# A change to a kernel

A Trainium2 kernel in Tile. Each change is traced through the code before it is run; then its result is given, and at the end why.

## The inputs

From the reference program:

~~~python
kernel_name = 'mk_recurrent_d1_jaxref_r4_cca3bb'
_drawn_inputs = setup_inputs
def setup_inputs(seed: int=0):
    np.random.seed(seed)
    _w = jnp.asarray
    def _L0_attn_setup():
        import jax, jax.numpy as jnp
        import numpy as np
        BATCH, SEQ, D_MODEL, N_HEADS, D_HEAD = (2, 512, 512, 16, 128)
        ATTN_SCALE = np.sqrt(D_HEAD).astype(np.float32)
        IGNORE = jnp.float32(-100000.0)
        key = jax.random.key(seed)
        ks = jax.random.split(key, 5)
        init = 1.0 / np.sqrt(D_MODEL)
        return {'x': jax.random.normal(ks[0], (BATCH, SEQ, D_MODEL), jnp.float32), 'W_Q': jax.random.normal(ks[1], (N_HEADS, D_MODEL, D_HEAD), jnp.float32) * init, 'W_K': jax.random.normal(ks[2], (N_HEADS, D_MODEL, D_HEAD), jnp.float32) * init, 'W_V': jax.random.normal(ks[3], (N_HEADS, D_MODEL, D_HEAD), jnp.float32) * init, 'W_O': jax.random.normal(ks[4], (N_HEADS, D_HEAD, D_MODEL), jnp.float32) * init, 'b_Q': jnp.zeros((N_HEADS, D_HEAD), jnp.float32), 'b_K': jnp.zeros((N_HEADS, D_HEAD), jnp.float32), 'b_V': jnp.zeros((N_HEADS, D_HEAD), jnp.float32), 'b_O': jnp.zeros((D_MODEL,), jnp.float32)}
    _L0_attn_in = _L0_attn_setup()
    def _L0_ffn_setup():
        import jax, jax.numpy as jnp
        import numpy as np
        HIDDEN = 512
        INTER = 1408
        B, S = (2, 512)
        def _ternary(key, shape):
            return jax.random.randint(key, shape, -1, 2).astype(jnp.float32)
        key = jax.random.key(seed)
        ks = jax.random.split(key, 7)
        x = jax.random.normal(ks[0], (B, S, HIDDEN), dtype=jnp.float32)
        gate_w = _ternary(ks[1], (INTER, HIDDEN))
        up_w = _ternary(ks[2], (INTER, HIDDEN))
        down_w = _ternary(ks[3], (HIDDEN, INTER))
        gate_s = jax.random.uniform(ks[4], (INTER,), minval=0.01, maxval=0.1, dtype=jnp.float32)
        up_s = jax.random.uniform(ks[5], (INTER,), minval=0.01, maxval=0.1, dtype=jnp.float32)
        down_s = jax.random.uniform(ks[6], (HIDDEN,), minval=0.01, maxval=0.1, dtype=jnp.float32)
        return {'x': x, 'gate_w': gate_w, 'up_w': up_w, 'down_w': down_w, 'gate_s': gate_s, 'up_s': up_s, 'down_s': down_s}
    _L0_ffn_in = _L0_ffn_setup()
    _d = {'L0_attn_x': _L0_attn_in['x'], 'L0_attn_W_Q': _L0_attn_in['W_Q'], 'L0_attn_W_K': _L0_attn_in['W_K'], 'L0_attn_W_V': _L0_attn_in['W_V'], 'L0_attn_W_O': _L0_attn_in['W_O'], 'L0_attn_b_Q': _L0_attn_in['b_Q'], 'L0_attn_b_K': _L0_attn_in['b_K'], 'L0_attn_b_V': _L0_attn_in['b_V'], 'L0_attn_b_O': _L0_attn_in['b_O'], 'L0_ffn_gate_w': _L0_ffn_in['gate_w'], 'L0_ffn_up_w': _L0_ffn_in['up_w'], 'L0_ffn_down_w': _L0_ffn_in['down_w'], 'L0_ffn_gate_s': _L0_ffn_in['gate_s'], 'L0_ffn_up_s': _L0_ffn_in['up_s'], 'L0_ffn_down_s': _L0_ffn_in['down_s']}
    _x0 = _d['L0_attn_x']
    _d['L0_attn_x'] = jax.random.normal(jax.random.fold_in(jax.random.key(seed), 1), (4, 512, 512), dtype=_x0.dtype)
    del _x0
    return _d
def setup_inputs(seed=0):
    import zlib
    import numpy as np
    out = dict(_drawn_inputs(seed))
    spreads = {'L0_attn_b_Q': (0.0, 0.315),
     'L0_attn_b_K': (0.0, 0.8),
     'L0_attn_b_V': (0.0, 0.1),
     'L0_attn_b_O': (0.0, 0.1)}
    factors = {}
    for name, (base, spread) in spreads.items():
        noise = np.random.default_rng([zlib.crc32(name.encode()), seed]).standard_normal(out[name].shape)
        drawn = base * np.exp(spread * noise) if base else spread * noise
        out[name] = jnp.asarray(drawn.astype(out[name].dtype))
    for name, factor in factors.items():
        out[name] = (out[name] * factor).astype(out[name].dtype)
    return out
~~~

## The kernel

This version passes the check below. Parts that the changes do not touch are left out, as marked.

~~~python
import math
from contextlib import ExitStack
import concourse.bass as bass
import concourse.tile as tile
from concourse import mybir
from concourse.bass import ts
from concourse.masks import make_causal_mask, make_identity
from concourse._compat import with_exitstack
F32 = mybir.dt.float32
F32R = mybir.dt.float32r
I32 = mybir.dt.int32
AF = mybir.ActivationFunctionType
ALU = mybir.AluOpType
AX = mybir.AxisListType
PSUM = bass.MemoryType.PSUM
P = 128
HG = 2
IGNORE = -100000.0
EPS = 1e-5
BIG = 3.0e38
WARM = 20
LINGER = 8
LOW_BITS = (1 << 12) - 1
class Split:
    def __init__(self, hi, lo):
        self.hi, self.lo = hi, lo
    def __getitem__(self, at):
        return Split(self.hi[at], self.lo[at])
    @property
    def hi32(self):
        return self.hi.bitcast(F32)
# ... lines 32 to 47 left out
):
    nc = tc.nc
    B, S, D = x.shape
    H, E = w_o.shape[0], w_o.shape[1]
    NF = gate_w.shape[0]
    ND = D // P
    NT = S // P
    NG = H // HG
    SCALE = 1.0 / math.sqrt(E)
    const = ctx.enter_context(tc.tile_pool(name="const", bufs=1))
    keep = ctx.enter_context(tc.tile_pool(name="keep", bufs=1))
    dram = ctx.enter_context(tc.tile_pool(name="dram", bufs=1, space=bass.MemoryType.DRAM))
    xnT = [
        Split(
            keep.tile([P, ND, S], F32R, name=f"xh{b}", tag=f"xh{b}"),
            keep.tile([P, ND, S], F32R, name=f"xl{b}", tag=f"xl{b}"),
# ... lines 64 to 66 left out
    acc_d = [
        [dram.tile([P, D], F32, name=f"acc{b}_{t}", tag=f"acc{b}_{t}") for t in range(NT)]
        for b in range(B)
    ]
    sum_d = [dram.tile([P, 2 * D], F32, name=f"sum{f}", tag=f"sum{f}") for f in range(NF)]
    def mm3(ps, a, b, first, last):
        nc.tensor.matmul(ps, a.hi, b.lo, start=first, stop=False)
        nc.tensor.matmul(ps, a.hi, b.hi, start=False, stop=False)
        nc.tensor.matmul(ps, a.lo, b.hi, start=False, stop=last)
    def mm3_all(ps, pairs):
        todo = [
            (getattr(a, i), getattr(b, k))
            for i, k in (("hi", "hi"), ("lo", "hi"), ("hi", "lo"))
            for a, b in pairs
        ]
        for n, (l, r) in enumerate(todo):
            nc.tensor.matmul(ps, l, r, start=n == 0, stop=n == len(todo) - 1)
            if side:
                side.pop(0)()
    side = []
    with ExitStack() as at:
        here = at.enter_context(tc.tile_pool(name="here", bufs=1))
        lnp = at.enter_context(tc.tile_pool(name="lnp", bufs=NT))
        small = at.enter_context(tc.tile_pool(name="small", bufs=8))
        rawp = at.enter_context(tc.tile_pool(name="rawp", bufs=4))
        wqkp = at.enter_context(tc.tile_pool(name="wqkp", bufs=2))
        wvop = at.enter_context(tc.tile_pool(name="wvop", bufs=1))
        qkp = at.enter_context(tc.tile_pool(name="qkp", bufs=1))
        vp = at.enter_context(tc.tile_pool(name="vp", bufs=2 * NT))
        pp = at.enter_context(tc.tile_pool(name="pp", bufs=1))
        zp = at.enter_context(tc.tile_pool(name="zp", bufs=HG + 1))
        ap = at.enter_context(tc.tile_pool(name="ap", bufs=4))
        ps_st = at.enter_context(tc.tile_pool(name="ps_st", bufs=3, space=PSUM))
        ps_mm = at.enter_context(tc.tile_pool(name="ps_mm", bufs=5, space=PSUM))
        x_in = {}
        def load_x(b, t):
            xt = lnp.tile([P, D], F32, name="xt", tag="xt")
            nc.sync.dma_start(out=xt, in_=x[b, ts(t, P), :])
            x_in[b, t] = xt
        here.tile([P, 40], F32, name="pad")
        ident = here.tile([P, P], F32, name="ident")
        mask = here.tile([P, S], F32, name="mask")
        eps = here.tile([P, 1], F32, name="eps")
        def load_const(pool, src, shape, name):
            t = pool.tile(shape, F32, name=name)
            nc.gpsimd.dma_start(out=t, in_=src)
            return t
        load_on = [nc.sync]
        def stage(src, name):
            r = rawp.tile([P, D], F32, name=name, tag="raw")
            load_on[0].dma_start(out=r, in_=src)
            return r
        def split_w(dst, raw):
            nc.scalar.copy(dst.hi, raw)
            return lambda on: on.tensor_tensor(dst.lo, raw, dst.hi32, ALU.subtract)
        def flat(s):
            return Split(s.hi.rearrange("p c e -> p (c e)"), s.lo.rearrange("p c e -> p (c e)"))
        def weight(pool, shape, name, tag):
            return Split(
                pool.tile(shape, F32R, name=name + "h", tag=tag + "h"),
                pool.tile(shape, F32R, name=name + "l", tag=tag + "l"),
            )
        wq, wk, wv, wo = {}, {}, {}, {}
        pending = []
        def split_pending(n, on=nc.gpsimd):
            lows = []
            for due, dst, raw in [p for p in pending if p[0] <= n]:
                lows.append(split_w(dst, raw))
                if on is not None:
                    lows[-1](on)
            pending[:] = [p for p in pending if p[0] > n]
            return lows
        def prepare(due, dst, src, name):
            pending.append((due, dst, stage(src, name)))
        def prepare_qk(h, due, due_k=None):
            for d, src, n, when in ((wq, w_q, "wq", due), (wk, w_k, "wk", due_k or due)):
                d[h] = weight(wqkp, [P, ND, E], f"{n}{h}", n)
                prepare(when, flat(d[h]), src[h].rearrange("p c e -> p (c e)"), f"{n}r{h}")
        def prepare_v(g, due):
            both = wvop.tile([P, 2, ND, HG * E], F32R, name=f"wv{g}", tag="wv")
            wv[g] = Split(both[:, 0], both[:, 1])
            wv[g].both = both
            half = ND // 2
            for i in range(2):
                c = slice(i * half, (i + 1) * half)
                src = w_v[g][:, c, :].rearrange("p c e -> p (c e)")
                prepare(due, flat(wv[g][:, c, :]), src, f"wvr{g}_{i}")
        def prepare_o(g, due):
            wo[g] = weight(wvop, [P, HG, D], f"wo{g}", "wo")
            for i in range(HG):
                prepare(due, wo[g][:, i, :], w_o[g * HG + i], f"wor{g}_{i}")
        xn_of, lo_of = {}, {}
        mv_of, ln_of = {}, {}
        def ln_stats(b, tt, only=None, mv=None):
            todo = list(enumerate(tt))
            if only is not None:
                todo = todo[only]
            if mv is None:
                mv = small.tile([P, len(tt), 2], F32, name="mv")
            for k, t in todo:
                st = small.tile([P, 6], F32, name="st")
                nc.vector.bn_stats(out=st, in_=x_in[b, t])
                nc.vector.bn_aggr(out=mv[:, k, :], in_=st)
            mv_of[b, tuple(tt)] = mv
            return mv
        def ln_sd(b, tt):
            mv = mv_of.pop((b, tuple(tt)))
            sd = small.tile([P, len(tt)], F32, name="sd")
            nc.scalar.activation(sd, mv[:, :, 1], AF.Sqrt, bias=eps)
            for k, t in enumerate(tt):
                ln_of[b, t] = mv[:, k, :], sd[:, k : k + 1]
        def table(func):
            nc.scalar.activation(small.tile([P, 1], F32, name="junk"), eps, func)
        def warm_up(n=WARM):
            junk = ps_st.tile([P, NT, P], F32, name="warm", tag="st")
            for k in range(n):
                nc.tensor.transpose(junk[:, k % NT, :], ident, ident)
        def ln_normalize(b, t):
            xt = x_in.pop((b, t))
            mv, sd = ln_of.pop((b, t))
            rstd = small.tile([P, 1], F32, name="rstd")
            nc.vector.reciprocal(rstd, sd)
            xn = lnp.tile([P, D], F32, name="xn")
            nc.vector.tensor_scalar(xn, xt, mv[:, 0:1], rstd, ALU.subtract, ALU.mult)
            xn_of[b, t] = xn
        def ln_transpose(b, t):
            for step in ln_transposes(b, t):
                step()
        def ln_transposes(b, t):
# ... lines 196 to 199 left out
            def step(c):
                if c == 0:
                    tr.append(pool.tile([P, ND, P], F32, name="tr", tag=tag))
                nc.tensor.transpose(tr[0][:, c, :], xn[:, ts(c, P)], ident)
                if c == ND - 1:
                    nc.scalar.copy(to.hi, tr[0])
                    lo_of[b, t] = lambda: nc.vector.tensor_tensor(
                        to.lo, tr[0], to.hi32, ALU.subtract
                    )
            return [lambda c=c: step(c) for c in range(ND)]
        def ln_low(b, t):
            lo_of.pop((b, t))()
        v_of, v_rest = {}, []
        def project_v(g, b, t):
            v = weight(vp, [P, HG * E], f"v{g}_{b}_{t}", "v")
            if g == 0:
                ps = ps_mm.tile([P, HG * E], F32, name="psv", tag="mm")
# ... lines 217 to 219 left out
            else:
                ps = ps_mm.tile([P, 2, HG * E], F32, name="psv", tag="mm")
# ... lines 222 to 230 left out
                if not v_rest:
                    v_rest.append(lnp.tile([P, D], F32, name="v_rest", tag="xn"))
# ... lines 233 to 237 left out
        def project(b, h, w, bias, name, parts=1):
            both = qkp.tile([P, 2, S], F32R, name=name, tag=name)
            q = Split(both[:, 0, :], both[:, 1, :])
            q.both = both
            for k in range(parts):
                at_ = ts(k, S // parts)
                ps = ps_mm.tile([P, S // parts], F32, name="ps" + name, tag="mm")
# ... lines 245 to 251 left out
        PACK = ((3,), (2,), (1, 0))
        Q = 32
        NQ = P // Q
        NS = NT * (NT + 1) // 2
        row = [t * (t + 1) // 2 * P for t in range(NT)]
        slot = [j * NT - j * (j - 1) // 2 for j in range(NT)]
        def softmax(qT, kT, between):
            p = pp.tile([P, NS * P], F32, name="p", tag="p")
            of = [p[:, row[t] : row[t] + (t + 1) * P] for t in range(NT)]
            nmax = {}
            for pack in PACK:
                sc = ps_st.tile([P, S], F32, name="sc", tag="st")
# ... lines 264 to 275 left out
                for t in pack:
                    n = (t + 1) * P
                    add = mask[:, S - n :]
                    if t == 0:
                        add = small.tile([P, P], F32, name="add", bufs=1)
                        nc.vector.tensor_tensor(add, two[:, P:], mask[:, S - P :], ALU.add)
                    nmax[t] = small.tile([P, 1], F32, name="nmax", bufs=8)
# ... lines 283 to 292 left out
            for pack in PACK:
                for t in pack:
                    tot = small.tile([P, 1], F32, name="tot", bufs=8)
                    rtot = small.tile([P, 1], F32, name="rtot", bufs=8)
# ... lines 297 to 304 left out
        def turn_p(of):
            sq = pp.tile([P, NQ, NS, Q], F32, name="sq", tag="sq")
# ... lines 307 to 318 left out
            by_query = dram.tile([NQ, Q, NQ, NS * Q], F32, name="turn", tag="turn", bufs=2)
# ... lines 320 to 323 left out
            raw = pp.tile([P, NQ, NS * Q], F32, name="ptr", tag="ptr", bufs=2)
# ... lines 325 to 329 left out
        def p_split():
            both = pp.tile([P, 2, NS, P], F32R, name="pt", tag="pt")
            pt = Split(both[:, 0], both[:, 1])
            pt.both = both
            return pt
# ... lines 335 to 339 left out
                def dst(part):
                    return part[:, :, k * Q : (k + half) * Q].rearrange(
                        "p s (b i) -> p b s i", i=Q
                    )
# ... lines 344 to 347 left out
        def transpose_p(of):
            pt = p_split()
            pairs = [(j, t) for j in range(NT) for t in range(j, NT)]
            for s0 in range(0, NS, NT):
                n = min(NT, NS - s0)
                tr = ps_st.tile([P, n, P], F32, name="trp", tag="st")
# ... lines 354 to 360 left out
        def attend(h, pt, vs, joined):
            z = ps_mm.tile([P, NT, P], F32, name="z", tag="mm")
# ... lines 363 to 373 left out
            if joined:
                z2 = ps_mm.tile([P, 2, P], F32, name="z2", tag="mm")
# ... lines 376 to 381 left out
            def leave(at_, src):
                nc.scalar.activation(zT.hi[:, at_], src, AF.Identity, bias=bias)
                nc.vector.scalar_tensor_tensor(
                    zT.lo[:, at_], src, bias, zT.hi32[:, at_], ALU.add, ALU.subtract
                )
# ... lines 387 to 390 left out
            rest = small.tile([P, 2, P], F32, name="rest", bufs=1)
# ... lines 392 to 397 left out
        def load_acc(g, b, t, a=None):
            if g > 0:
                if a is None:
                    a = ap.tile([P, D], F32, name="a", tag="a")
                nc.scalar.dma_start(out=a, in_=acc_d[b][t])
                acc_in[b, t] = a
        def project_out(g, b, t, zTs):
            ps = ps_mm.tile([P, D], F32, name="pso", tag="mm")
            for i in range(HG):
                mm3(ps, zTs[i][:, t, :], wo[g][:, i, :], i == 0, i == HG - 1)
            if g == 0:
                a = ap.tile([P, D], F32, name="a", tag="a")
                nc.vector.tensor_tensor(a, ps, bo_bc, ALU.add)
            else:
                a = acc_in.pop((b, t))
                nc.vector.tensor_tensor(a, ps, a, ALU.add)
            nc.sync.dma_start(out=acc_d[b][t], in_=a)
        def small_const():
            t = const.tile([P, 3 * H + 2 * NF], F32, name="consts")
            nc.scalar.dma_start(out=t, in_=consts)
            parts, at_ = [], 0
            for n in (H, H, H, NF, NF):
                parts.append(t[:, at_ : at_ + n])
                at_ += n
            return parts
        bits = here.tile([P, D], I32, name="bits")
        found = []
        def load_look(src, name):
            raw = lnp.tile([P, D], F32, name=name, tag="xt")
            nc.scalar.dma_start(out=raw, in_=src)
            return raw
        def look(*tiles):
            for t in tiles:
                nc.vector.tensor_tensor(bits, bits, t.bitcast(I32), ALU.bitwise_or)
        def chores():
            sums = [lnp.tile([P, D], F32, name=f"sums{k}", tag="xn") for k in range(2)]
# ... lines 434 to 461 left out
        def low_bits():
            nc.vector.tensor_single_scalar(bits, bits, LOW_BITS, ALU.bitwise_and)
            low = here.tile([P, 1], F32, name="low")
            nc.vector.tensor_reduce(low, bits, AX.X, ALU.max)
            return low
        def any_of(low):
            tot = ps_mm.tile([1, 1], F32, name="lows", tag="mm")
            nc.tensor.matmul(tot, low, ones, start=True, stop=True)
            got = const.tile([1, 1], I32, name="inexact")
            nc.vector.tensor_copy(got, tot)
            return got
        with tc.manual_schedule():
# ... lines 474 to 485 left out
            ones = here.tile([P, 1], F32, name="ones")
# ... lines 487 to 536 left out
            def attend_last(before, pt):
                g, b, i = before
                joined = B * HG < heads.index(before) < len(heads) - 3
                zs.setdefault((g, b), []).append(attend(g * HG + i, pt, v_of[g, b], joined))
            for n, (g, b, i) in enumerate(heads):
# ... lines 542 to 551 left out
                def fill(ks):
                    for t in ks:
                        if i == 0 and not (n == 0 and t < 2):
                            project_v(g, b, t)
                        if i == HG - 1 and prev is not None:
                            project_out(*prev, t, zs[prev])
                early = n < HG * HG or nxt is None
                norms = [lambda t=t: ln_normalize(b + 1, t) for t in range(NT)] if ln_next else []
                of = softmax(qT, kT, norms if n > 0 else [])
                if n > 0 and early:
# ... lines 562 to 596 left out
                if nxt is None:
                    a_last = wvop.tile([P, NT, D], F32, name="a_last", tag="wv")
# ... lines 599 to 619 left out
                if ln_next:
                    side.extend([lambda: None] * (2 * ND))
                    for t in range(NT):
                        side.extend(ln_transposes(b + 1, t))
                        side.append(lambda t=t: ln_low(b + 1, t))
                    fill(range(half, NT))
                    while side:
# ... lines 627 to 632 left out
                if not ln_next:
                    fill(range(half, NT))
                before = g, b, i
                if n == len(heads) - 4:
                    assert found
                    low = low_bits()
                if n == len(heads) - 3:
                    inexact = any_of(low)
            last = (NG - 1, B - 1)
            zs[last].append(attend(H - 1, pt, v_of[last], False))
            for t in range(NT):
                project_out(*last, t, zs[last])
            warm_up(LINGER)
    def silu_product(o, pd, c, a, xt):
        nc.vector.tensor_tensor(o[:, c], pd, ds_bc[:, c], ALU.mult)
        nc.scalar.activation(o[:, c], o[:, c], AF.Silu)
        nc.vector.tensor_tensor(o[:, c], o[:, c], a[:, c], ALU.mult)
        nc.vector.tensor_tensor(o[:, c], o[:, c], xt[:, c], ALU.add)
    def ffn_exact():
        with ExitStack() as ff:
            tp = ff.enter_context(tc.tile_pool(name="tp", bufs=1))
            fw = ff.enter_context(tc.tile_pool(name="fw", bufs=3))
            wdp = ff.enter_context(tc.tile_pool(name="wdp", bufs=1))
            hp = ff.enter_context(tc.tile_pool(name="hp", bufs=NF + 1))
            fp = ff.enter_context(tc.tile_pool(name="fp", bufs=2))
            fa = ff.enter_context(tc.tile_pool(name="fa", bufs=3))
            ps_x = ff.enter_context(tc.tile_pool(name="ps_x", bufs=3, space=PSUM))
            ps_y = ff.enter_context(tc.tile_pool(name="ps_y", bufs=1, space=PSUM))
            ps_z = ff.enter_context(tc.tile_pool(name="ps_z", bufs=2, space=PSUM))
            ps_d = ff.enter_context(tc.tile_pool(name="ps_d", bufs=2, space=PSUM))
            N2, D2 = S // 2, ND // 2
            PLAIN = (4, 1, 0, 0)
            blk = [
                [[xnT[b][:, k * D2 : (k + 1) * D2, ts(n, N2)] for n in range(2)] for k in range(2)]
                for b in range(B)
            ]
            first_t = Split(
                tp.tile([P, 3, D2, N2], F32R, name="th"), tp.tile([P, 3, D2, N2], F32R, name="tl")
            )
            t_of = {}
            def sums_of(b):
                (b11, b12), (b21, b22) = blk[b]
                if b < 2:
                    home = first_t
                else:
                    home = Split(
                        *(
                            part.rearrange("p c s -> p (c s)")[:, : 3 * D2 * N2].rearrange(
                                "p (k c s) -> p k c s", k=3, c=D2
                            )
                            for part in (xnT[b - 2].hi, xnT[b - 2].lo)
                        )
                    )
                t1, t2, t4 = (home[:, k] for k in range(3))
                t_of[b] = t1, t2, b12, t4
                p, q = (fp.tile([P, D2, N2], F32, name=n, tag=n, bufs=1) for n in ("tp", "tq"))
                dve = nc.vector.tensor_tensor
                def low(part):
                    return part.lo.bitcast(F32)
                steps = (
                    (p, b12.hi32, b11.hi32, ALU.subtract),
                    (q, low(b12), low(b11), ALU.subtract),
                    (p, p, q, ALU.add),
                    (t1, p),
                    (q, b22.hi32, p, ALU.subtract),
                    (q, q, low(b22), ALU.add),
                    (t1.lo, p, t1.hi32, ALU.subtract),
                    (t2, q),
                    (p, b21.hi32, q, ALU.subtract),
                    (p, p, low(b21), ALU.add),
                    (t2.lo, q, t2.hi32, ALU.subtract),
                    (t4, p),
                    (q, q, b11.hi32, ALU.subtract),
                    (q, q, low(b11), ALU.subtract),
                    (t4.lo, p, t4.hi32, ALU.subtract),
                    (b12, q),
                    (b12.lo, q, b12.hi32, ALU.subtract),
                )
                for o, *of in steps:
                    if len(of) == 1:
                        nc.scalar.copy(o.hi, *of)
                    else:
                        dve(o, *of)
                        yield
            wd, hid = {}, {}
            def load_down(k):
                wd[k] = wdp.tile([P, D], F32R, name=f"wd{k}", tag=f"wd{k}")
                nc.gpsimd.dma_start(out=wd[k], in_=down_w[k])
            def load(src, shape, tag, bufs=None):
                t = fw.tile(shape, F32R, name=tag, tag=tag, **({"bufs": bufs} if bufs else {}))
                nc.gpsimd.dma_start(out=t, in_=src)
                return t
            def product(ps, w, x_, more=False):
                todo = [
                    (w[:, c, :], part[:, c, :])
                    for part in (x_.hi, x_.lo)
                    for c in range(w.shape[1])
                ]
                for k, (l, r) in enumerate(todo):
                    nc.tensor.matmul(
                        ps, l, r, start=not more and k == 0, stop=k == len(todo) - 1,
                        skip_group_check=more,
                    )
            def leave_hid(b, hd):
                s = Split(
                    hp.tile([P, S], F32R, name="hh", tag="hh"),
                    hp.tile([P, S], F32R, name="hl", tag="hl"),
                )
                hid.setdefault(b, []).append(s)
                nc.scalar.copy(s.hi, hd)
                yield
                nc.vector.tensor_tensor(s.lo, hd, s.hi32, ALU.subtract)
            def times(o, up, f, sg):
                nc.vector.scalar_tensor_tensor(
                    o, up, us_sb[:, f : f + 1], sg, ALU.mult, ALU.mult
                )
            def silu(g, f):
                nc.scalar.activation(g, g, AF.Silu, scale=gs_sb[:, f : f + 1])
            def plain(b, f):
                g = load(gate_w[f], [P, ND, P], "wg")
                u1 = load(up_w[f][:, :D2], [P, D2, P], "wu1", 2)
                u2 = load(up_w[f][:, D2:], [P, D2, P], "wu2", 4)
                pg = ps_x.tile([P, S], F32, name="pg", tag="x")
                pu = ps_z.tile([P, S], F32, name="pu", tag="z")
                x_ = xnT[b]
                gated = []
                def gate():
                    product(pg, g, x_)
                    for k in range(2):
                        sg = fp.tile([P, N2], F32, name=f"sg{k}", tag=f"sg{k}")
                        nc.scalar.activation(
                            sg, pg[:, ts(k, N2)], AF.Silu, scale=gs_sb[:, f : f + 1]
                        )
                        gated.append(sg)
                def up():
                    product(pu, u1, x_[:, :D2, :])
                    product(pu, u2, x_[:, D2:, :], True)
                    hd = fp.tile([P, S], F32, name="hd")
                    for k in range(2):
                        times(hd[:, ts(k, N2)], pu[:, ts(k, N2)], f, gated[k])
                    for _ in leave_hid(b, hd):
                        pass
                return [(1, gate), (5, up)]
            def seven(b, f):
                (b11, _), (b21, b22) = blk[b]
                t1, t2, t3, t4 = t_of[b]
                g = load(gate_w[f], [P, ND, P], "wg")
                u2_ = load(up_w[f][:, D2:], [P, D2, P], "wu2", 4)
                s_ = load(sum_d[f][:, : 3 * D2 * P].rearrange("p (c i) -> p c i", i=P),
                          [P, 3 * D2, P], "ws")
                s4 = load(sum_d[f][:, 3 * D2 * P :].rearrange("p (c i) -> p c i", i=P),
                          [P, D2, P], "ws4", 4)
                s1, s2, s3 = (s_[:, k * D2 : (k + 1) * D2] for k in range(3))
                px = ps_x.tile([P, N2], F32, name="px", tag="x")
                pz = ps_z.tile([P, N2], F32, name="pz", tag="z")
                made = {}
                def temp(name):
                    made[name] = fp.tile(
                        [P, N2], F32, name=name, tag=name, bufs=1 if name in ("s1", "u3") else 2
                    )
                    return made[name]
                def plus(o, ps, t):
                    nc.vector.tensor_tensor(temp(o), ps, made[t], ALU.add)
                def at0():
                    product(px, g[:, :D2], b11)
                    nc.scalar.copy(temp("s1"), px)
                def at1():
                    py = ps_y.tile([P, N2], F32, name="py", tag="y")
                    product(py, g[:, D2:], b21)
                    plus("sg0", py, "s1")
                def at3():
                    product(px, s2, t2, True)
                    nc.scalar.copy(temp("u2"), px)
                    silu(made["sg0"], f)
                def at5():
                    product(pz, s1, t1)
                def at6():
                    product(px, s3, t3, True)
                    nc.scalar.copy(temp("u3"), px)
                def at8():
                    plus("c22", pz, "u3")
                def at9():
                    product(px, u2_, t4, True)
                    made["hd"] = fp.tile([P, S], F32, name="hd")
                def at10():
                    times(made["hd"][:, :N2], px, f, made["sg0"])
                def at11():
                    product(pz, s4, b22, True)
                    plus("sg1", pz, "u2")
                def at13():
                    silu(made["sg1"], f)
                def at14():
                    times(made["hd"][:, N2:], made["c22"], f, made["sg1"])
                    made["left"] = leave_hid(b, made["hd"])
                def at16():
                    next(made["left"])
                def at17():
                    next(made["left"], None)
                return [
                    (0, at0), (1, at1), (3, at3), (5, at5), (6, at6), (8, at8), (9, at9),
                    (10, at10), (11, at11), (13, at13), (14, at14), (16, at16), (17, at17),
                ]
            tail_in = {}
            def load_tail(b, t):
                a = fa.tile([P, D], F32, name="fa")
                nc.sync.dma_start(out=a, in_=acc_d[b][t])
                xt = fa.tile([P, D], F32, name="fx")
                nc.sync.dma_start(out=xt, in_=x[b, ts(t, P), :])
                tail_in[b, t] = a, xt
            class Down:
                def __init__(self, b, t, c=slice(0, D), store=nc.sync, o=None):
                    self.b, self.t, self.c, self.store = b, t, c, store
                    self.o = fp.tile([P, D], F32, name="o") if o is None else o
                    self.ps = ps_d.tile([P, c.stop - c.start], F32, name="pd", tag="pd")
                def add(self, ff_):
                    for f in ff_:
                        h_ = hid[self.b][f][:, ts(self.t, P)]
                        for part in (h_.hi, h_.lo):
                            nc.tensor.matmul(
                                self.ps, part, wd[f][:, self.c],
                                start=f == 0 and part is h_.hi,
                                stop=f == NF - 1 and part is h_.lo,
                            )
                    return self
                def leave(self, last=True):
                    a, xt = tail_in[self.b, self.t]
                    silu_product(self.o, self.ps, self.c, a, xt)
                    self.store.dma_start(
                        out=out[self.b, ts(self.t, P), self.c], in_=self.o[:, self.c]
                    )
            with tc.manual_schedule():
                events, sums = [], sums_of(0)
                def run(upto):
                    events.sort(key=lambda e: e[0])
                    while events and events[0][0] < upto:
                        events.pop(0)[1]()
                def advance(n=99):
                    for _ in range(n):
                        next(sums, None)
                units = [(b, f) for b in range(B) for f in range(NF)]
                for k, (b, f) in enumerate(units):
                    at_ = 7 * k
                    if b > 0 and f == 1:
                        run(at_)
                        for e in [e for e in events if e[2] == k - 2]:
                            events.remove(e)
                            e[1]()
                        if b == 1:
                            sums = sums_of(b)
                            advance()
                        for t in range(NT):
                            Down(b - 1, t).add(range(NF)).leave()
                            if t + 3 < NT:
                                load_tail(b - 1, t + 3)
                    if f < PLAIN[b]:
                        unit = plain(b, f)
                        if b == 0:
                            advance((6, 3, 2, 1)[f])
                    else:
                        if b == 0 and f == PLAIN[b]:
                            advance()
                        unit = seven(b, f)
                    if b == 0:
                        load_down(f)
                    if 0 < b < B - 1 and f == 2:
                        sums = sums_of(b + 1)
                    if 0 < b < B - 1 and 2 <= f < 9:
                        unit = sorted(
                            unit + [(2, lambda: advance(1)), (5, lambda: advance(1))],
                            key=lambda e: e[0],
                        )
                    events += [(at_ + n, what, k) for n, what in unit]
                    run(at_ + 7)
                    if f == NF - 1:
                        for t in range(3):
                            load_tail(b, t)
                last = B - 1
                n0 = 7 * len(units)
                d0 = Down(last, 0).add(range(0, 4))
                run(n0 + 3)
                d0.add(range(4, 7))
                run(n0 + 5)
                d0.add(range(7, NF - 1))
                run(n0 + 99)
                d1 = Down(last, 1).add(range(NF - 1))
                d0.add([NF - 1]).leave()
                load_tail(last, 3)
                d1.add([NF - 1]).leave()
                Down(last, 2).add(range(NF)).leave()
                h_ = D // 2
                d3 = Down(last, 3, slice(0, h_)).add(range(NF))
                d3.leave()
                Down(last, 3, slice(h_, D), nc.scalar, d3.o).add(range(NF)).leave()
    def ffn(exact):
        with ExitStack() as ff:
            fraw = None if exact else ff.enter_context(tc.tile_pool(name="fraw", bufs=2))
            fw = ff.enter_context(tc.tile_pool(name="fw", bufs=6 if exact else 2))
            wdp = ff.enter_context(tc.tile_pool(name="wdp", bufs=1))
            hp = ff.enter_context(tc.tile_pool(name="hp", bufs=NF + 1))
            fp = ff.enter_context(tc.tile_pool(name="fp", bufs=2))
            fa = ff.enter_context(tc.tile_pool(name="fa", bufs=NT if exact else 2))
            ps_g = ff.enter_context(tc.tile_pool(name="ps_g", bufs=2, space=PSUM))
            ps_d = ff.enter_context(tc.tile_pool(name="ps_d", bufs=2, space=PSUM))
            def fsplit(pool, shape, name, tag):
                return Split(
                    pool.tile(shape, F32R, name=name + "h", tag=tag + "h"),
                    pool.tile(shape, F32R, name=name + "l", tag=tag + "l"),
                )
            def fweight(pool, src, name, tag):
                hi = pool.tile([P, D], F32R, name=name + "h", tag=tag + "h")
                if exact:
                    nc.gpsimd.dma_start(out=hi, in_=src)
                    return Split(hi, None)
                lo = pool.tile([P, D], F32R, name=name + "l", tag=tag + "l")
                raw = fraw.tile([P, D], F32, name="r" + name, tag="fraw")
                nc.sync.dma_start(out=raw, in_=src)
                nc.scalar.copy(hi, raw)
                nc.vector.tensor_tensor(lo, raw, hi.bitcast(F32), ALU.subtract)
                return Split(hi, lo)
            def mm(ps, acts, w, weights_stay, first, last):
                pairs = [(acts.lo, w.hi), (acts.hi, w.hi)]
                if not exact:
                    pairs.append((acts.hi, w.lo))
                for k, (a, b) in enumerate(pairs):
                    l, r = (b, a) if weights_stay else (a, b)
                    nc.tensor.matmul(
                        ps, l, r, start=first and k == 0, stop=last and k == len(pairs) - 1
                    )
            wd, hid = {}, {}
            def gate_up(b, f):
                ps = {}
                ws = {}
                for n, src in (("g", gate_w), ("u", up_w)):
                    ws[n] = fweight(fw, src[f].rearrange("p c i -> p (c i)"), f"w{n}{f}", "w" + n)
                if b == 0 and f >= NF // 2:
                    for k in range(2 * (f - NF // 2), min(NF, 2 * (f - NF // 2 + 1))):
                        wd[k] = fweight(wdp, down_w[k], f"wd{k}", f"wd{k}")
                for n in "gu":
                    ps[n] = ps_g.tile([P, S], F32, name="p" + n, tag="p" + n)
                    w = Split(ws[n].hi.rearrange("p (c i) -> p c i", i=P),
                              None if exact else ws[n].lo.rearrange("p (c i) -> p c i", i=P))
                    for c in range(ND):
                        mm(ps[n], xnT[b][:, c, :],
                           Split(w.hi[:, c, :], None if exact else w.lo[:, c, :]),
                           True, c == 0, c == ND - 1)
                sg = fp.tile([P, S], F32, name="sg")
                nc.scalar.activation(sg, ps["g"], AF.Silu, scale=gs_sb[:, f : f + 1])
                hd = fp.tile([P, S], F32, name="hd")
                nc.vector.scalar_tensor_tensor(
                    hd, ps["u"], us_sb[:, f : f + 1], sg, ALU.mult, ALU.mult
                )
                s = fsplit(hp, [P, S], f"h{f}", "h")
                nc.scalar.copy(s.hi, hd)
                nc.vector.tensor_tensor(s.lo, hd, s.hi32, ALU.subtract)
                hid.setdefault(b, []).append(s)
            tail_in = {}
            def load_tail(b, tt):
                for t in tt:
                    a = fa.tile([P, D], F32, name="fa")
                    nc.sync.dma_start(out=a, in_=acc_d[b][t])
                    xt = fa.tile([P, D], F32, name="fx")
                    nc.sync.dma_start(out=xt, in_=x[b, ts(t, P), :])
                    tail_in[b, t] = a, xt
            def down(b, t, parts=1, store=nc.sync):
                if not exact:
                    load_tail(b, [t])
                a, xt = tail_in.pop((b, t))
                o = fp.tile([P, D], F32, name="o")
                for k in range(parts):
                    c = ts(k, D // parts)
                    pd = ps_d.tile([P, D // parts], F32, name="pd")
                    for f in range(NF):
                        w = Split(wd[f].hi[:, c], None if exact else wd[f].lo[:, c])
                        mm(pd, hid[b][f][:, ts(t, P)], w, False, f == 0, f == NF - 1)
                    nc.vector.tensor_tensor(o[:, c], pd, ds_bc[:, c], ALU.mult)
                    nc.scalar.activation(o[:, c], o[:, c], AF.Silu)
                    nc.vector.tensor_tensor(o[:, c], o[:, c], a[:, c], ALU.mult)
                    nc.vector.tensor_tensor(o[:, c], o[:, c], xt[:, c], ALU.add)
                    (store if k == parts - 1 else nc.sync).dma_start(out=out[b, ts(t, P), c], in_=o[:, c])
            with tc.manual_schedule():
                for b in range(B):
                    for f in range(NF):
                        gate_up(b, f)
                        if f == 0 and b > 0:
                            for t in range(NT):
                                down(b - 1, t)
                    if exact:
                        load_tail(b, range(NT))
                for t in range(NT):
                    down(B - 1, t, *((2, nc.scalar) if t == NT - 1 else ()))
    flag = nc.values_load(inexact, min_val=0, max_val=P * LOW_BITS)
    with tc.If(flag == 0) as cond:
        ffn_exact()
    with cond.Else():
        ffn(False)
def kernel(**inputs):
    import numpy as np
    import concourse.bacc as bacc
    from concourse.bass_utils import run_bass_kernel_spmd
    a = {k: np.asarray(v) for k, v in inputs.items()}
    x = a["L0_attn_x"]
    H, D, E = a["L0_attn_W_Q"].shape
    F = a["L0_ffn_gate_w"].shape[0]
    ND, NF = D // P, F // P
    def by_head(w):
        return w.reshape(H, ND, P, E).transpose(0, 2, 1, 3)
    def by_chunk(w):
        return w.reshape(NF, P, ND, P).transpose(0, 3, 2, 1)
    laid = {
        "x": x,
        "w_q": by_head(a["L0_attn_W_Q"]),
        "w_k": by_head(a["L0_attn_W_K"]),
        "w_v": a["L0_attn_W_V"]
        .reshape(H // HG, HG, ND, P, E)
        .transpose(0, 3, 2, 1, 4)
        .reshape(H // HG, P, ND, HG * E),
        "w_o": a["L0_attn_W_O"],
        "consts": np.concatenate(
            [
                a["L0_attn_b_Q"].T,
                a["L0_attn_b_K"].T,
                a["L0_attn_b_V"].T,
                a["L0_ffn_gate_s"].reshape(NF, P).T,
                a["L0_ffn_up_s"].reshape(NF, P).T,
            ],
            axis=1,
        ),
        "b_o": a["L0_attn_b_O"].reshape(1, D),
        "gate_w": by_chunk(a["L0_ffn_gate_w"]),
        "up_w": by_chunk(a["L0_ffn_up_w"]),
        "down_w": a["L0_ffn_down_w"].T.reshape(NF, P, D),
        "down_s": a["L0_ffn_down_s"].reshape(1, D),
    }
    nc = bacc.Bacc("TRN2", target_bir_lowering=False, num_devices=1)
    arrays, args = {}, []
    for name, v in laid.items():
        v = np.ascontiguousarray(v)
        arrays[f"in_{name}"] = v
        args.append(
            nc.dram_tensor(f"in_{name}", v.shape, mybir.dt.from_np(v.dtype), kind="ExternalInput").ap()
        )
    args.append(nc.dram_tensor("out_0", x.shape, F32, kind="ExternalOutput").ap())
    with tile.TileContext(nc) as tc:
        kernel_body(tc, *args)
    r = run_bass_kernel_spmd(nc, [arrays], core_ids=[0])
    return r.results[0]["out_0"]
~~~

## The check

Each version is built for the chip and then run in the instruction-level simulator with its race detector on. The run must end, and the outputs must be finite and agree with the reference within bounds. A version can fail by a data race, a semaphore race, a deadlock, NaN or inf, wrong values, a read of memory that it has not written, or a refusal by the build. The simulator fills memory that was never written with NaN and refuses most reads of bytes that still belong to an earlier tile. Tile gives a tile its slot at its first write; tiles of one tag take their slots in the order in which the code first writes them, while other ready work may be reordered; a deadlock over slots is found when the kernel is built.

## Change 1, to the kernel above

~~~diff
--- before.py
+++ after.py
@@ -830,7 +830,7 @@
                     next(made["left"], None)
                 return [
                     (0, at0), (1, at1), (3, at3), (5, at5), (6, at6), (8, at8), (9, at9),
-                    (10, at10), (11, at11), (13, at13), (14, at14), (16, at16), (17, at17),
+                    (10, at10), (11, at11), (13.5, at13), (15.5, at14), (17.5, at16), (19, at17),
                 ]
             tail_in = {}
             def load_tail(b, t):
@@ -898,7 +898,7 @@
                         sums = sums_of(b + 1)
                     if 0 < b < B - 1 and 2 <= f < 9:
                         unit = sorted(
-                            unit + [(2, lambda: advance(1)), (5, lambda: advance(1))],
+                            unit + [(2.5, lambda: advance(1)), (5.5, lambda: advance(1))],
                             key=lambda e: e[0],
                         )
                     events += [(at_ + n, what, k) for n, what in unit]
@@ -911,7 +911,7 @@
                 d0 = Down(last, 0).add(range(0, 4))
                 run(n0 + 3)
                 d0.add(range(4, 7))
-                run(n0 + 5)
+                run(n0 + 6)
                 d0.add(range(7, NF - 1))
                 run(n0 + 99)
                 d1 = Down(last, 1).add(range(NF - 1))
~~~

### Trace

1. The hunks.
 - Hunk 1: in `seven`, `at13`, `at14`, `at16`, `at17` move from 13, 14, 16, 17 to 13.5, 15.5, 17.5, 19. Tags touched: `sg1`, `c22`, `hd` (two slots each) and `hh`/`hl` (NF+1 = 12).
 - Hunk 2: the `advance(1)` events move from 2, 5 to 2.5, 5.5. They touch `tp`/`tq`, the t blocks and b12.
 - Hunk 3: `run(n0 + 5)` becomes `run(n0 + 6)`, ahead of the `d0` matmuls for f 7..9.
 - No shape, operand or pool size changes.

2. Keys. `events.sort(key=lambda e: e[0])` takes mixed int and float and is stable; `run(upto)` pops times strictly below `upto`. Inside one unit the order stays 11, 13.5, 15.5, 17.5, 19, so `made["left"]` is set by `at14` before `at16` and `at17` call `next`.

3. Steady rotation, units k, k+1, k+2 at bases 0, 7, 14. Does a later read hold a slot too long?
 - `c22`: written at 8, 15, 22; unit k is read at 15.5. The writer at 15 takes the other slot, and the one at 22 comes after the read.
 - `sg1`: written at 11, 18, 25; unit k is read at 15.5.
 - `hd`: first written at 10, 17, 24; the last read is `at17` at 19, before 24.
 - Each old reader is emitted before the third allocation, so no in-order engine queue waits on its own later instruction.

4. PSUM. `px` is last read in `at10` and `pz` in `at11`; `at14` reads SBUF `c22` and `px` is not involved. The moved events contain no PSUM operand. Bank lifetimes are unchanged.

5. Transition from seven to plain: b=1, f=0 is unit 11 (base 77) and `PLAIN[1]` is 1. Does its `hd` at `up` (77+5 = 82) collide with unit 9? The `hd` writes are unit 9 at 73, unit 10 at 80, unit 11 at 82, so unit 11 needs unit 9's slot. Unit 9's `at17` now falls at 63+19 = 82, a tie. Unit 9's event already stands in `events` when unit 11's are appended by `events += ...`; the stable sort keeps it first. The subtract that reads `hd` is emitted before the write. The tie resolves safely.

6. `sg1` at the same place: unit 8 is written at 67 and read at 71.5; unit 9 written at 74, read at 78.5; plain `gate` writes at 78 into unit 8's slot; unit 10 writes at 81 into unit 9's slot, after 78.5. Plain's own is read at 82. `sg0` keeps its times. The opposite transition, units 3 to 4, has plain `up` at 26 before unit 4 begins at 28.

7. `hh`/`hl` slots and `hid` order. Batch 0 appends units 0..8, unit 9 at 80.5, then unit 11 (batch 1) at 82: 11 slots. Unit 10 takes the twelfth. It is forced at k=12 by `e[2] == k - 2`: its remaining events 85.5, 87.5, 89 are removed and run in order, since `run(84)` has left the list sorted. `Down(0, t)` follows with all eleven `hid[0]` entries. Unit 9's latest event, 82, is under 84. In general unit k-3 ends at 7k-21+19 = 7k-2, below `run(at_)`. The next `hh` write, unit 12 at 101.5, follows the Down reads.

8. Hunk 2. `steps` has 17 entries, 4 of them copies, so 13 yields; f 2..8 gives 14 advances. The first for b=1 is at 91+2.5, after unit 10's last read of xnT[0] at 81 (`at11`); the last is at 133+5.5 = 138.5, popped by `run(140)`, before unit 22 uses `t_of[2]`. For b=2 (units 24..30) the generator for batch 3, which writes xnT[1], starts at 170.5; unit 21's last matmul is at 158. The last advance, 215.5, precedes unit 33. Its b12 belongs to the next batch, which nobody is reading.

9. Tail. There are 44 units and n0 = 308. f=6 (unit 39) ends at 292. f=8 (unit 41) ends at 287+19 = 306, before 308. f=9 (unit 42, base 294) writes hi at 311.5 and lo at 313. `d0.add(range(7, NF - 1))` reads both parts of f=9. Is lo written by then? `run(314)` pops 313, so `hid[3][9].lo` is emitted first; a bound of 313 would have missed it, and the third hunk covers exactly this. Unit 43's 314.5, 316.5, 318.5, 320 fall under `run(n0 + 99)`, ahead of `d0.add([NF - 1])`. `d0` sits in its own `ps_d` bank.

10. Engine cycles: `at11` (TensorE, VectorE), Silu on ScalarE, `at14` VectorE, copy on ScalarE, subtract on VectorE are emitted in dependency order everywhere, the forced place included. Arithmetic is unchanged. The riskiest access is unit 11's `hd` write at 82, closed by the stable sort; next is f=9's lo, closed by `run(n0 + 6)`. The forecast is a pass.

Verdict before the run: it passes the check (chance of passing: 95 in 100).

### Result

The version passed the check. It also gave the right result on a Trainium2 chip.

## Why change 1 passed

A near version read memory that it had not written, or went out of bounds:

~~~text
RuntimeError: Attempt to read data for sbuf tensor hl_14907 (id: 2675) accessed memory that's potentially conflicting with
  - hl_14057 (line 739, id: 2507)
~~~

From that version to this one:

~~~diff
--- before.py
+++ after.py
@@ -912,5 +912,5 @@
                 run(n0 + 3)
                 d0.add(range(4, 7))
-                run(n0 + 5)
+                run(n0 + 6)
                 d0.add(range(7, NF - 1))
                 run(n0 + 99)
~~~

`run` pops only events with `events[0][0] < upto`. With `NF` = 11 there are 44 units, so `n0` = 308. Batch 3, f=9 is unit 42, base 294. Its `at16` copies `s.hi` at 311.5, and `at17` at 19 emits `nc.vector.tensor_tensor(s.lo, hd, s.hi32, ALU.subtract)` at 313. Next, `d0.add(range(7, NF - 1))` reads `h_.hi` and `h_.lo` for f 7, 8 and 9. Of the tail's `run` bounds this is the tightest.

`run(n0 + 6)` pops everything below 314, so the lo part is written first. The near version had `run(n0 + 5)`: 313 is not below 313, so the matmuls on f=9's `h_.lo` were emitted before that tile's first write. Its slot, one of `NF + 1` = 12 of tag `hl`, still held an older tile. The message says so: a read of `hl_14907` conflicting with `hl_14057`. That `hl_14907` is f=9's low part is likely; the message names no unit. In the kernel before the change, `(17, at17)` put that write at 311, inside `run(n0 + 5)`.

The deciding rule is the code's strict comparison, together with the simulator's refusal to read bytes of an earlier tile. The passing run and the chip result agree with it.

The trace in hindsight. The forecast was right. Step 9 decided it: f=9's lo is due at 313, "a bound of 313 would have missed it", which is exactly what the near version's run showed. Recounted: unit 9's `at17` at 63+19 = 82 ties with unit 11's `up` at 77+5 = 82; unit k-3 ends at 7k-2; 17 steps less 4 copies give 13 yields against 14 advances; unit 43's last event is at 320. The result is consistent with the stable-sort tie in step 5 and the 12-slot count in step 7; neither was tested alone. No step rested on left-out lines.

To carry over. When events in a time-ordered list are delayed, recompute each fixed `run` bound that precedes a consumer outside the list, and check the last producer's time against the strict comparison, for the lo part as well as the hi part.
